# Layer 0 row gathers on the Pool queue: two in flight, one semaphore per slot, chunk-ready signalling moved to the end of each chunk

A Trainium2 kernel in raw Bass, reviewed for correctness before it was run.

## The reference

~~~python
import numpy as np
import jax
import jax.numpy as jnp
def _softmax(x, axis=-1):
    return jax.nn.softmax(x, axis=axis)
def _gelu(x):
    return jax.nn.gelu(x, approximate=True)
def _silu(x):
    return jax.nn.silu(x)
def _sigmoid(x):
    return jax.nn.sigmoid(x)
def _layernorm(x, axis=-1, eps=1e-05):
    m = jnp.mean(x, axis=axis, keepdims=True)
    v = jnp.var(x, axis=axis, keepdims=True)
    return (x - m) / jnp.sqrt(v + eps)
def _scatter_add(tgt, idx, src, axis=0):
    return tgt.at[idx].add(src)
def _segment_sum(src, seg, n):
    return jax.ops.segment_sum(src, seg, n)
kernel_name = 'mk_gnn_resnorm_d2_gnn_r8_3ecc0a'
def setup_inputs(seed: int=0):
    np.random.seed(seed)
    _w = jnp.asarray
    def _rec_inputs():
        import jax
        import jax.numpy as jnp
        _gk = jax.random.key(seed)
        x = -0.000202 + 1 * jax.random.normal(jax.random.fold_in(_gk, 1), (6250, 128), jnp.float32)
        _s = jax.random.randint(jax.random.fold_in(_gk, 2), (100000,), 0, 6250, jnp.int32)
        _d = jax.random.randint(jax.random.fold_in(_gk, 3), (100000,), 0, 6250, jnp.int32)
        _loop = jnp.arange(6250, dtype=jnp.int32)
        src = jnp.concatenate([_s, _d, _loop])
        dst = jnp.concatenate([_d, _s, _loop])
        _o = jnp.argsort(dst, stable=True)
        src = src[_o]
        dst = dst[_o]
        edge_attr_128 = -4.21973e-05 + 0.999841 * jax.random.normal(jax.random.fold_in(_gk, 11), (206250, 128), jnp.float32)
        edge_attr_16 = 0.000196303 + 1.00016 * jax.random.normal(jax.random.fold_in(_gk, 12), (206250, 16), jnp.float32)
        edge_weight1 = jax.random.uniform(jax.random.fold_in(_gk, 14), (206250, 1), jnp.float32, 0.0, 0.999999)
        return (x, src, dst, edge_attr_128, edge_attr_16, edge_weight1)
    x, src, dst, edge_attr_128, edge_attr_16, edge_weight1 = _rec_inputs()
    def _L0_gnn_setup():
        import jax, jax.numpy as jnp
        import numpy as np
        H, C = (4, 32)
        NEG_SLOPE = 0.2
        LN_EPS = 1e-05
        N_NODES = 6250
        N_EDGES = 200000
        IN_CH = 128
        EDGE_DIM = 16
        key = jax.random.key(seed)
        ks = jax.random.split(key, 10)
        sc = 0.1
        return {'x': jax.random.normal(ks[0], (N_NODES, IN_CH), jnp.float32), 'edge_index': jax.random.randint(ks[1], (2, N_EDGES), 0, N_NODES, jnp.int32), 'edge_attr': jax.random.normal(ks[2], (N_EDGES, EDGE_DIM), jnp.float32), 'W_lin': jax.random.normal(ks[3], (H * C, IN_CH), jnp.float32) * sc, 'W_edge': jax.random.normal(ks[4], (H * C, EDGE_DIM), jnp.float32) * sc, 'att_src': jax.random.normal(ks[5], (1, H, C), jnp.float32) * sc, 'att_dst': jax.random.normal(ks[6], (1, H, C), jnp.float32) * sc, 'att_edge': jax.random.normal(ks[7], (1, H, C), jnp.float32) * sc, 'bias': jnp.zeros((H * C,), jnp.float32), 'ln_gamma': jnp.ones((H * C,), jnp.float32), 'ln_beta': jnp.zeros((H * C,), jnp.float32)}
    _L0_gnn_all = _L0_gnn_setup()
    _L0_gnn_in = {k: v for k, v in _L0_gnn_all.items() if k in ('W_lin', 'W_edge', 'att_src', 'att_dst', 'att_edge', 'bias', 'ln_gamma', 'ln_beta')}
    del _L0_gnn_all
    def _L1_gnn_setup():
        import jax, jax.numpy as jnp
        import numpy as np
        N_NODES = 6250
        N_EDGES = 75000
        HIDDEN = 128
        N_HEADS = 8
        HEAD_DIM = HIDDEN // N_HEADS
        key = jax.random.key(seed)
        ks = jax.random.split(key, 7)
        x = jax.random.normal(ks[0], (N_NODES, HIDDEN), dtype=jnp.float32)
        w_ij = jax.random.normal(ks[1], (N_EDGES, HIDDEN), dtype=jnp.float32)
        edge_index = jax.random.randint(ks[2], (2, N_EDGES), 0, N_NODES, dtype=jnp.int64)
        cutoff = jax.random.uniform(ks[3], (N_EDGES, 1), dtype=jnp.float32)
        scale = 1.0 / np.sqrt(HIDDEN)
        Wq = jax.random.normal(ks[4], (HIDDEN, HIDDEN), dtype=jnp.float32) * scale
        Wk = jax.random.normal(ks[5], (HIDDEN, HIDDEN), dtype=jnp.float32) * scale
        Wv = jax.random.normal(ks[6], (HIDDEN, HIDDEN), dtype=jnp.float32) * scale
        return {'x': x, 'w_ij': w_ij, 'edge_index': edge_index, 'cutoff': cutoff, 'Wq': Wq, 'Wk': Wk, 'Wv': Wv}
    _L1_gnn_all = _L1_gnn_setup()
    _L1_gnn_in = {k: v for k, v in _L1_gnn_all.items() if k in ('Wq', 'Wk', 'Wv')}
    del _L1_gnn_all
    return {'x': x, 'src': src, 'dst': dst, 'edge_attr_128': edge_attr_128, 'edge_attr_16': edge_attr_16, 'edge_weight1': edge_weight1, 'L0_gnn_W_lin': _L0_gnn_in['W_lin'], 'L0_gnn_W_edge': _L0_gnn_in['W_edge'], 'L0_gnn_att_src': _L0_gnn_in['att_src'], 'L0_gnn_att_dst': _L0_gnn_in['att_dst'], 'L0_gnn_att_edge': _L0_gnn_in['att_edge'], 'L0_gnn_bias': _L0_gnn_in['bias'], 'L0_gnn_ln_gamma': _L0_gnn_in['ln_gamma'], 'L0_gnn_ln_beta': _L0_gnn_in['ln_beta'], 'L1_gnn_Wq': _L1_gnn_in['Wq'], 'L1_gnn_Wk': _L1_gnn_in['Wk'], 'L1_gnn_Wv': _L1_gnn_in['Wv']}
def reference(x, src, dst, edge_attr_128, edge_attr_16, edge_weight1, L0_gnn_W_lin, L0_gnn_W_edge, L0_gnn_att_src, L0_gnn_att_dst, L0_gnn_att_edge, L0_gnn_bias, L0_gnn_ln_gamma, L0_gnn_ln_beta, L1_gnn_Wq, L1_gnn_Wk, L1_gnn_Wv):
    import jax
    import jax.numpy as jnp
    def _L0_gnn_ref(x, edge_index, edge_attr, W_lin, W_edge, att_src, att_dst, att_edge, bias, ln_gamma, ln_beta):
        import jax, jax.numpy as jnp
        import numpy as np
        H, C = (4, 32)
        NEG_SLOPE = 0.2
        LN_EPS = 1e-05
        N_NODES = 6250
        N_EDGES = 200000
        IN_CH = 128
        EDGE_DIM = 16
        N = x.shape[0]
        src, dst = (edge_index[0], edge_index[1])
        xl = (x @ W_lin.T).reshape(N, H, C)
        ef = (edge_attr @ W_edge.T).reshape(-1, H, C)
        x_j = xl[src]
        x_i = xl[dst]
        alpha = (x_i * att_src).sum(-1) + (x_j * att_dst).sum(-1) + (ef * att_edge).sum(-1)
        alpha = jax.nn.leaky_relu(alpha, NEG_SLOPE)
        amax = jax.ops.segment_max(alpha, dst, num_segments=N)
        e = jnp.exp(alpha - amax[dst])
        denom = jax.ops.segment_sum(e, dst, num_segments=N)
        alpha = e / (denom[dst] + 1e-16)
        msg = x_j * alpha[..., None]
        out = jax.ops.segment_sum(msg, dst, num_segments=N)
        out = out.reshape(N, H * C) + bias
        out = out + x
        mu = out.mean(-1, keepdims=True)
        var = ((out - mu) ** 2).mean(-1, keepdims=True)
        out = (out - mu) / jnp.sqrt(var + LN_EPS) * ln_gamma + ln_beta
        return jax.nn.elu(out)
    def _L1_gnn_ref(x, w_ij, edge_index, cutoff, Wq, Wk, Wv):
        import jax, jax.numpy as jnp
        import numpy as np
        N_NODES = 6250
        N_EDGES = 75000
        HIDDEN = 128
        N_HEADS = 8
        HEAD_DIM = HIDDEN // N_HEADS
        n = x.shape[0]
        q = (x @ Wq.T).reshape(n, N_HEADS, HEAD_DIM)
        k = (x @ Wk.T).reshape(n, N_HEADS, HEAD_DIM)
        v = (x @ Wv.T).reshape(n, N_HEADS, HEAD_DIM)
        src = edge_index[0]
        dst = edge_index[1]
        q_i = q[dst]
        k_j = k[src]
        v_j = v[src]
        w = w_ij.reshape(-1, N_HEADS, HEAD_DIM)
        alpha = jnp.sum(q_i * w * k_j, axis=-1) / jnp.sqrt(jnp.float32(HEAD_DIM))
        alpha = alpha * cutoff
        msgs = alpha[..., None] * v_j
        out = jax.ops.segment_sum(msgs, dst, num_segments=n)
        return out.reshape(n, HIDDEN)
    edge_index = jnp.stack([src, dst])
    x = _layernorm(x + _L0_gnn_ref(x, edge_index, edge_attr_16, L0_gnn_W_lin, L0_gnn_W_edge, L0_gnn_att_src, L0_gnn_att_dst, L0_gnn_att_edge, L0_gnn_bias, L0_gnn_ln_gamma, L0_gnn_ln_beta), axis=-1)
    x = _layernorm(x + _L1_gnn_ref(x, edge_attr_128, edge_index, edge_weight1, L1_gnn_Wq, L1_gnn_Wk, L1_gnn_Wv), axis=-1)
    return x
_drawn_inputs = setup_inputs
def setup_inputs(seed=0):
    import zlib
    import numpy as np
    out = dict(_drawn_inputs(seed))
    spreads = {'L0_gnn_bias': (0.0, 0.1), 'L0_gnn_ln_gamma': (1.0, 0.2), 'L0_gnn_ln_beta': (0.0, 0.1)}
    factors = {}
    for name, (base, spread) in spreads.items():
        noise = np.random.default_rng([zlib.crc32(name.encode()), seed]).standard_normal(out[name].shape)
        drawn = base * np.exp(spread * noise) if base else spread * noise
        out[name] = jnp.asarray(drawn.astype(out[name].dtype))
    for name, factor in factors.items():
        out[name] = (out[name] * factor).astype(out[name].dtype)
    return out
~~~

## The kernel before

This version passed the check below.

Parts that the change does not touch are left out, as marked.

~~~python
import numpy as np
import concourse.bass as bass
from concourse import mybir
F32 = mybir.dt.float32
BF16 = mybir.dt.bfloat16
I32 = mybir.dt.int32
ALU = mybir.AluOpType
ACT = mybir.ActivationFunctionType
AX = mybir.AxisListType
P = 128
NODES, FEAT = 6250, 128
EDGES = 206250
HEADS0, HEADS1 = 4, 8
EDGE_DIM = 16
GROUP = 8
CHUNK_GROUPS = 12
CHUNK_TILES = GROUP * CHUNK_GROUPS
RUNS = P // HEADS0
RUN = CHUNK_TILES * P // RUNS
RUN_TILES = RUN // P
TILES = -(-EDGES // P)
CHUNKS = -(-TILES // CHUNK_TILES)
TILES0 = CHUNKS * CHUNK_TILES
GROUPS0 = TILES0 // GROUP
GROUPS1 = -(-TILES // GROUP)
LAST_TILES = TILES - (CHUNKS - 1) * CHUNK_TILES
LAST_GROUPS = -(-LAST_TILES // GROUP)
NODE_BLOCKS = -(-(NODES + P) // P)
NODE_ROWS = NODE_BLOCKS * P
XROW = FEAT + HEADS0
PARTS = 3
BATCH = 5
BATCHES = NODE_BLOCKS // BATCH
RING_COLS = 2 * CHUNK_TILES * XROW
LN_EPS = 1e-5
SLOPE = 0.2
NEG = -1e30
assert GROUP * EDGE_DIM == P and CHUNKS % 2 == 1 and BATCHES % 2 == 0
assert RUN_TILES * RUNS == CHUNK_TILES and LAST_GROUPS % 2 == 0
def counter(eng, name):
    reg = eng.alloc_register(name)
    eng.reg_mov(reg, 0)
    return reg
def window_starts(eng, regs, base_row, first_group, pass_no):
    eng.reg_load(regs, base_row[0:1, bass.DynSlice(first_group, len(regs))])
    out = []
    for reg in regs:
        eng.reg_add(reg, reg, pass_no * P)
        eng.reg_alu(reg, reg, NODES, op=ALU.min)
        out.append(eng.snap(reg, min_val=0, max_val=NODES))
    return out
def wait_here(eng, sem, value, gate):
    eng.wait_ge(sem, value)
    eng.sem_inc(gate, 1)
def program(nc, xT, xpad, src_idx0, src_idx1, dst_tile, dst_row, dst_runs, base_rep, last_rep, base_row,
            ea_turned, ea, ew, w_linT, w_lin, att, w_edge, att_edge, wqkvT, rows, ident, iota, node_of, own_tile, sel, sel_parts, fold,
            out):
    S = nc.alloc_semaphore
    def sb(name, shape, dt=F32):
        return nc.alloc_sbuf_tensor(name, shape, dt).ap()
    x_table = nc.dram_tensor("x_table", [NODE_ROWS, XROW], F32, kind="Internal").ap()
    ai_table = nc.dram_tensor("ai_table", [NODE_ROWS, 3 * HEADS0], BF16, kind="Internal").ap()
    q_table = nc.dram_tensor("q_table", [NODE_ROWS, FEAT], F32, kind="Internal").ap()
    kv_table = nc.dram_tensor("kv_table", [NODE_ROWS, 2 * FEAT], F32, kind="Internal").ap()
    ident_sb = sb("ident_sb", [P, P])
    iota_sb = sb("iota_sb", [P, P])
    iota_pass = sb("iota_pass", [P, P])
    sel_sb = sb("sel_sb", [P, P])
    fold_sb = sb("fold_sb", [PARTS * HEADS0, HEADS0])
    sel_parts_sb = sb("sel_parts_sb", [P, PARTS * HEADS0])
    drel = sb("drel", [P, TILES0])
    base_sb = sb("base_sb", [1, GROUPS0], I32)
    passes_sb = sb("passes_sb", [P, 1], I32)
    sumT = sb("sumT", [P, NODE_ROWS])
    denT = sb("denT", [PARTS * HEADS0, NODE_ROWS])
    we_att = sb("we_att", [P, GROUP * HEADS0])
    base_f = sb("base_f", [P, GROUPS0])
    node_col = sb("node_col", [P, 1])
    node_pass = sb("node_pass", [P, 1])
    ring = sb("ring", [P, RING_COLS])
    x1_rows = ring[:, RING_COLS - NODE_ROWS:]
    work = sb("work", [P, 5 * GROUP * P])
    idx0 = [sb(f"idx{i}", [P, CHUNK_TILES], I32) for i in range(2)]
    idx0_in = [S(f"idx_in{i}") for i in range(2)]
    psum = nc.alloc_psum_tensor("psum", [P, 8 * 512], F32).ap()
    bank = [psum[:, i * 512:(i + 1) * 512] for i in range(4)]
# ... lines 87 to 105 left out
    AI = NODE_BLOCKS * HEADS0
# ... lines 107 to 121 left out
    PIECE_PAIRS = 5
    PIECES = NODE_BLOCKS // (2 * PIECE_PAIRS)
    PIECE_NODES = 2 * PIECE_PAIRS * P
    LOADS = ((0, 1), (1, 3), (3, PIECES))
    assert PIECES * PIECE_NODES == NODE_ROWS and at + 4 * AI <= RING_COLS
    pair_ps = [psum[:, (2 + j) * 512:(2 + j) * 512 + 2 * W0] for j in range(PIECE_PAIRS)]
    with nc.Block() as block:
# ... lines 129 to 146 left out
        def _(pool):
            for to, of in ((dst_i, dst_tile), (base_i, base_rep), (last_i, last_rep), (base_sb, base_row)):
                pool.dma_start(to, of).then_inc(ints_in, 16)
            for to, of in ((ident_sb, ident), (iota_sb, iota), (sel_sb, sel), (sel_parts_sb, sel_parts), (fold_sb, fold), (node_col, node_of)):
                pool.dma_start(to, of).then_inc(consts_in, 16)
            pool.dma_start(idx0[0], src_idx0[0, :, :]).then_inc(idx0_in[0], 16)
            pool.memset(denT, 0.0)
            pool.wait_ge(consts_in, 96)
# ... lines 155 to 173 left out
        def _(act):
            act.sem_inc(rows_copied, PIECE_PAIRS)
            for i in range(PIECES):
                for j in range(PIECE_PAIRS):
# ... lines 178 to 182 left out
        def _(dve):
            dve.sem_inc(ai_made, PIECE_PAIRS)
            dve.memset(sumT, 0.0)
            dve.wait_ge(weights_in, 96)
# ... lines 187 to 216 left out
            dve.drain()
            dve.tensor_scalar(passes_sb, passes_sb, 7, None, ALU.arith_shift_right)
            dve.drain()
            dve.tensor_scalar(passes_sb, passes_sb, 1, None, ALU.add)
    shared = dict(
        x_table=x_table, ai_table=ai_table, q_table=q_table, kv_table=kv_table, xpad=xpad,
        src_idx0=src_idx0, src_idx1=src_idx1, dst_row=dst_row, dst_runs=dst_runs, ea_turned=ea_turned,
        ea=ea, ew=ew, wqkvT=wqkvT, rows=rows, out=out, ident_sb=ident_sb, iota_sb=iota_sb,
        iota_pass=iota_pass, node_col=node_col, node_pass=node_pass, sel_sb=sel_sb, sel_parts_sb=sel_parts_sb, fold_sb=fold_sb,
        drel=drel, base_f=base_f, base_sb=base_sb, passes_sb=passes_sb, sumT=sumT, denT=denT,
        we_att=we_att, ring=ring, idx0=idx0, idx0_in=idx0_in, x1_rows=x1_rows, work=work, psum=psum, bank=bank, wide=wide)
    layer0(nc, S, sb, shared)
    between(nc, S, sb, shared)
    layer1(nc, S, sb, shared)
    final(nc, S, sb, shared)
def layer0(nc, S, sb, shared):
    k = shared
    GP = GROUP * P
    onehot = [k["work"][:, u * GP:(u + 1) * GP].rearrange("p (t n) -> p t n", t=GROUP) for u in range(2)]
    message = [k["work"][:, (2 + u) * GP:(3 + u) * GP].rearrange("p (t f) -> p t f", t=GROUP) for u in range(2)]
    onehotT = [k["work"][:, 4 * GP + u * GP // 2:4 * GP + (u + 1) * GP // 2].bitcast(BF16) for u in range(2)]
    dst_all = [sb(f"dst_all{i}", [P, GP], I32) for i in range(2)]
    ea_pair = [sb(f"ea_pair{i}", [P, 2, P]) for i in range(2)]
    idx = k["idx0"]
    runs_dst = sb("runs_dst", [P, RUN + 2], I32)
    ai_win = [sb(f"ai_win{i}", [P, 3 * HEADS0], BF16) for i in range(2)]
    zeros = sb("zeros", [P, CHUNK_TILES * HEADS0], BF16)
    score = sb("score", [P, HEADS0, CHUNK_TILES])
    ex = score
    ex_parts = sb("ex_parts", [P, CHUNK_TILES, PARTS, HEADS0], BF16)
    ex_group = [sb(f"ex_group{i}", [P, GROUP, PARTS, HEADS0], BF16) for i in range(2)]
    onehot_bf = [sb(f"onehot_bf{i}", [P, GROUP, P], BF16) for i in range(2)]
    edge_change = sb("edge_change", [P, RUN + 1])
    ahead = sb("ahead", [P, RUN])
    back = sb("back", [P, RUN])
    cols = sb("cols", [P, 8])
    rowbuf = sb("rowbuf", [1, 5 * P])
    carry = sb("carry", [1, HEADS0])
    x_rows = k["ring"][:, 0:2 * CHUNK_TILES * XROW].rearrange("p (t w) -> p t w", w=XROW)
    scores_ps = k["bank"][0][:, 0:CHUNK_TILES * HEADS0]
    runs_ps = k["bank"][1][:, 0:RUN]
    small_ps = k["bank"][2]
    den_ps = [k["bank"][3 - u][0:PARTS * HEADS0, 0:P] for u in range(2)]
    sum_ps = [k["wide"][1][:, u * 512:u * 512 + P] for u in range(2)]
    idx_in = k["idx0_in"]
    gathered = [S(f"gathered{i}") for i in range(2)]
    chunk_ready = S("chunk_ready")
    rows_released = S("rows_released")
    ea_in = [S(f"ea_in{i}") for i in range(2)]
    ea_used = S("ea_used")
    ai_in = [S(f"ai_in{i}") for i in range(2)]
    dst_in = [S(f"dst_in{i}") for i in range(2)]
    dst_used = S("dst_used")
    onehotT_made = S("onehotT_made")
    scores_added = S("scores_added")
    runs_in = S("runs_in")
    runs_used = S("runs_used")
    onehot_made = S("onehot_made")
    onehot_bf_made = S("onehot_bf_made")
    msg_made = S("msg_made")
    summed = S("summed")
    scores_summed = S("scores_summed")
    zeros_set = S("zeros_set")
    dve_to_pe = S("dve_to_pe")
    pe_to_dve = S("pe_to_dve")
    shifted = S("shifted")
    exp_done = S("exp_done")
    exT_done = S("exT_done")
    ex_copied = S("ex_copied")
    pe_gate = S("pe_gate")
    pool_gate = S("pool_gate")
    dve_gate = S("dve_gate")
    HALF = CHUNK_GROUPS // 2
    STEPS = 5
    run_ends = [ahead[:, RUN - 1:RUN], cols[:, 0:1], cols[:, 1:2]]
    with nc.Block() as block:
        @block.sync
        def _(sp):
            passes = sp.value_load(k["passes_sb"][0:1, 0:1], min_val=1, max_val=NODE_BLOCKS)
            visit = counter(sp, "sp_visit0")
            regs = [sp.alloc_register(f"sp_base0{u}") for u in range(2)]
            with sp.Fori(0, CHUNKS) as s:
                sp.wait_ge(runs_used, s + 1)
                sp.dma_start(runs_dst, k["dst_runs"][bass.DynSlice(s, 1), :, :].rearrange("o p n -> (o p) n"))\
                  .then_inc(runs_in, 16)
                with sp.Fori(0, HALF // 2) as g:
                    for u in range(2):
                        n = s * HALF + 2 * g + u
                        sp.wait_ge(ea_used, n + 1)
                        sp.dma_start(ea_pair[u], k["ea_turned"][bass.DynSlice(2 * n, 2), :, :].rearrange("g p e -> p g e"))\
                          .then_inc(ea_in[u], 16)
                with sp.Fori(0, passes) as r:
                    with sp.Fori(0, HALF) as g:
                        v = sp.snap(visit)
                        first_group = s * CHUNK_GROUPS + 2 * g
                        starts = window_starts(sp, regs, k["base_sb"], first_group, r)
                        for u in range(2):
                            sp.wait_ge(dst_used, 2 * v + u + 1)
                            sp.dma_start(dst_all[u], k["dst_row"][0:1, bass.DynSlice((first_group + u) * GP, GP)]
                                         .to_broadcast([P, GP])).then_inc(dst_in[u], 16)
                            sp.wait_ge(scores_added, 2 * v + u + 1)
                            sp.dma_start(ai_win[u], k["ai_table"][bass.DynSlice(starts[u], P), :]).then_inc(ai_in[u], 16)
                        sp.reg_add(visit, visit, 1)
        @block.gpsimd
        def _(pool):
            ALL = 16 * CHUNK_TILES
            def chunk(h, nth, s, tiles, before, following):
                wait_here(pool, idx_in[h], 16 * (nth + 1), pool_gate)
                wait_here(pool, rows_released, s + 1, pool_gate)
                for t in range(tiles):
                    pool.indirect_dma_start(x_rows[:, h * CHUNK_TILES + t, :], None, k["x_table"],
                                            bass.IndirectOffsetOnAxis(idx[h][:, t:t + 1], 0))\
                        .then_inc(gathered[h], 16)
                    if t == 4:
                        if before is not None:
                            pool.wait_ge(gathered[1 - h], before)
                            pool.sem_inc(chunk_ready, 1)
                        if following is not None:
                            pool.dma_start(idx[1 - h], k["src_idx0"][bass.DynSlice(following, 1), :, :]
                                           .rearrange("o p n -> (o p) n")).then_inc(idx_in[1 - h], 16)
            chunk(0, 0, 0, CHUNK_TILES, None, 1)
            PAIRS = CHUNKS // 2 - 1
            with pool.Fori(0, PAIRS) as i:
                chunk(1, i, 2 * i + 1, CHUNK_TILES, ALL * (i + 1), 2 * i + 2)
                chunk(0, i + 1, 2 * i + 2, CHUNK_TILES, ALL * (i + 1), 2 * i + 3)
            chunk(1, PAIRS, CHUNKS - 2, CHUNK_TILES, ALL * (PAIRS + 1), CHUNKS - 1)
            chunk(0, PAIRS + 1, CHUNKS - 1, LAST_TILES, ALL * (PAIRS + 1), None)
            pool.wait_ge(gathered[0], ALL * (PAIRS + 1) + 16 * LAST_TILES)
            pool.sem_inc(chunk_ready, 1)
        @block.tensor
        def _(pe):
            passes = pe.value_load(k["passes_sb"][0:1, 0:1], min_val=1, max_val=NODE_BLOCKS)
            d_visit = counter(pe, "pe_d_visit0")
            c_visit = counter(pe, "pe_c_visit0")
            def open_scores(s):
                pe.matmul(scores_ps, zeros[:, 0:P], zeros, start=True, stop=False)
                for g in range(CHUNK_GROUPS):
                    if g % 2 == 0:
                        pe.wait_ge(ea_in[g // 2 % 2], 16 * (s * (HALF // 2) + g // 4 + 1))
                    last = pe.matmul(scores_ps[:, g * GROUP * HEADS0:(g + 1) * GROUP * HEADS0],
                                     ea_pair[g // 2 % 2][:, g % 2, :], k["we_att"], start=False, stop=False)
                    if g % 2 == 1:
                        last.then_inc(ea_used, 1)
            def scores_group(d, g):
                pe.wait_ge(onehotT_made, d * CHUNK_GROUPS + g + 1)
                pe.wait_ge(ai_in[g % 2], 16 * (d * HALF + g // 2 + 1))
                for t in range(GROUP):
                    at = (g * GROUP + t) * HEADS0
                    for part in range(PARTS):
                        last = pe.matmul(scores_ps[:, at:at + HEADS0], onehotT[g % 2][:, t * P:(t + 1) * P],
                                         ai_win[g % 2][:, part * HEADS0:(part + 1) * HEADS0],
                                         start=False, stop=False)
                last.then_inc(scores_added, 1)
            def close_scores():
                pe.matmul(scores_ps, zeros[:, 0:P], zeros, start=False, stop=True).then_inc(scores_summed, 1)
            def maxima(s):
                pe.wait_ge(dve_to_pe, STEPS * s + 1)
                for t in range(RUN_TILES):
                    last = pe.transpose(runs_ps[:, t * P:(t + 1) * P],
                                        score.rearrange("p h (c t) -> p (h c) t", t=RUN_TILES)[:, :, t], k["ident_sb"])
                last.then_inc(pe_to_dve, 1)
                pe.wait_ge(dve_to_pe, STEPS * s + 2)
                for c in range(3):
                    last = pe.transpose(small_ps[0:1, c * P:(c + 1) * P], run_ends[c], k["ident_sb"])
                last.then_inc(pe_to_dve, 1)
                wait_here(pe, dve_to_pe, STEPS * s + 3, pe_gate)
                pe.transpose(small_ps[:, 400:401], rowbuf[0:1, 3 * P:4 * P], k["ident_sb"][0:1, 0:1]).then_inc(pe_to_dve, 1)
                pe.wait_ge(dve_to_pe, STEPS * s + 4)
                pe.transpose(small_ps[0:1, 0:P], back[:, 0:1], k["ident_sb"]).then_inc(pe_to_dve, 1)
                wait_here(pe, dve_to_pe, STEPS * s + 5, pe_gate)
                pe.transpose(small_ps[:, 402:403], rowbuf[0:1, 3 * P:4 * P], k["ident_sb"][0:1, 0:1]).then_inc(pe_to_dve, 1)
                pe.wait_ge(exp_done, s + 1)
                for t in range(RUN_TILES):
                    pe.transpose(runs_ps[:, t * P:(t + 1) * P], ahead[:, t * P:(t + 1) * P], k["ident_sb"])
                pe.matmul(small_ps[:, 404:405], k["sel_sb"], cols[:, 5:6], start=True, stop=True)
# ... lines 392 to 410 left out
            close_scores()
            with pe.Fori(0, CHUNKS - 1) as s:
                maxima(s)
                open_scores(s + 1)
# ... lines 415 to 421 left out
                close_scores()
            maxima(CHUNKS - 1)
            with pe.Fori(0, passes) as r:
                c = pe.snap(c_visit)
                for g in range(LAST_GROUPS):
                    sums_group(c, g)
                pe.reg_add(c_visit, c_visit, LAST_GROUPS)
        @block.scalar
        def _(act):
            passes = act.value_load(k["passes_sb"][0:1, 0:1], min_val=1, max_val=NODE_BLOCKS)
            group = counter(act, "act_group0")
            def chunk(s, groups):
                act.wait_ge(shifted, s + 1)
                act.activation(ahead, back, ACT.Exp)
                act.activation(cols[:, 5:6], cols[:, 4:5], ACT.Exp).then_inc(exp_done, 1)
                act.wait_ge(exT_done, s + 1)
                act.activation(ex.rearrange("p h (c t) -> p (h c) t", t=RUN_TILES),
                               runs_ps.rearrange("p (t q) -> p q t", t=RUN_TILES), ACT.Copy).then_inc(ex_copied, 1)
                with act.Fori(0, passes) as r:
                    with act.Fori(0, groups // 2) as g:
# ... lines 442 to 449 left out
                        act.reg_add(group, group, 2)
            with act.Fori(0, CHUNKS - 1) as s:
                chunk(s, CHUNK_GROUPS)
            chunk(CHUNKS - 1, LAST_GROUPS)
        @block.vector
        def _(dve):
# ... lines 456 to 458 left out
            regs = [dve.alloc_register(f"dve_base0{u}") for u in range(2)]
            before = dve.alloc_register("dve_base_before0")
            dve.memset(zeros, 0.0).then_inc(zeros_set, 1)
            dve.memset(carry, NEG)
            dve.memset(cols, 0.0)
            for credit, n in ((rows_released, 2), (ea_used, 2), (dst_used, 2), (scores_added, 2), (runs_used, 1),
                              (summed, 2)):
                dve.sem_inc(credit, n)
            def first_pass():
                dve.drain()
# ... lines 469 to 471 left out
            def next_pass():
                dve.drain()
                for numbers in (k["node_pass"], k["iota_pass"]):
                    dve.tensor_scalar(numbers, numbers, float(P), None, ALU.add)
                dve.drain()
            def scores_onehot(u, v, group):
# ... lines 478 to 482 left out
            def maxima(s):
# ... lines 484 to 486 left out
                dve.drain()
                dve.tensor_scalar(edge_change, edge_change, NEG, None, ALU.mult)
                dve.drain()
                dve.tensor_reduce(out=cols[:, 0:1], in_=edge_change[:, 0:RUN], axis=AX.X, op=ALU.min)
                dve.tensor_reduce(out=cols[:, 1:2], in_=edge_change[:, 1:RUN + 1], axis=AX.X, op=ALU.min)
                dve.wait_ge(scores_summed, s + 1)
                dve.wait_ge(chunk_ready, s + 1)
                dve.tensor_tensor(out=score.rearrange("p h t -> p t h"),
                                  in0=scores_ps.rearrange("p (t h) -> p t h", h=HEADS0),
                                  in1=x_rows[:, bass.DynSlice((s % 2) * CHUNK_TILES, CHUNK_TILES), FEAT:XROW],
                                  op=ALU.add)
                dve.drain()
# ... lines 499 to 513 left out
                dve.memset(by_head(pen)[:, :, 0:1], 2 * NEG)
                dve.memset(by_head(pen_back)[:, :, RUNS - 1:RUNS], 2 * NEG)
                dve.drain()
                dve.tensor_tensor_scan(over, pen, ends, 0.0, ALU.add, ALU.max)
                dve.drain()
                dve.tensor_copy(by_head(into)[:, :, 1:RUNS], by_head(over)[:, :, 0:RUNS - 1])
                dve.tensor_copy(by_head(into)[:, :, 0:1], carry3).then_inc(dve_to_pe, 1)
                dve.drain()
                dve.tensor_copy(carry3, by_head(over)[:, :, RUNS - 1:RUNS])
                dve.wait_ge(pe_to_dve, 5 * s + 3)
                dve.tensor_copy(cols[:, 2:3], small_ps[:, 400:401])
# ... lines 525 to 533 left out
                dve.drain()
                dve.tensor_copy(by_head(into)[:, :, 0:RUNS - 1], by_head(over)[:, :, 1:RUNS])
                dve.memset(by_head(into)[:, :, RUNS - 1:RUNS], 2 * NEG).then_inc(dve_to_pe, 1)
                dve.wait_ge(pe_to_dve, 5 * s + 5)
                dve.tensor_copy(cols[:, 3:4], small_ps[:, 402:403])
# ... lines 539 to 542 left out
                dve.drain()
                dve.tensor_scalar(cols[:, 4:5], cols[:, 4:5], 0.0, None, ALU.min)
                dve.tensor_tensor(out=back, in0=runs_ps, in1=back, op=ALU.subtract).then_inc(shifted, 1)
                dve.reg_load(regs[0], k["base_sb"][0:1, bass.DynSlice(s * CHUNK_GROUPS, 1)])
# ... lines 547 to 562 left out
            def make(u, s, tile):
                dve.tensor_tensor(out=onehot[u], in0=k["iota_pass"].unsqueeze(1).to_broadcast([P, GROUP, P]),
                                  in1=k["drel"][:, bass.DynSlice(s * CHUNK_TILES + tile, GROUP)].unsqueeze(2)
                                  .to_broadcast([P, GROUP, P]), op=ALU.is_equal).then_inc(onehot_made, 1)
                dve.tensor_tensor(
                    out=message[u].rearrange("p t (h f) -> p t h f", h=HEADS0),
                    in0=x_rows[:, bass.DynSlice((s % 2) * CHUNK_TILES + tile, GROUP), 0:FEAT]
                    .rearrange("p t (h f) -> p t h f", h=HEADS0),
                    in1=ex[:, :, bass.DynSlice(tile, GROUP)].rearrange("p h t -> p t h").unsqueeze(3)
# ... lines 572 to 578 left out
            def messages(s, groups, more):
                first_pass()
                with dve.Fori(0, passes) as r:
                    def pair(g, first):
# ... lines 583 to 588 left out
                        else:
                            dve.drain()
                        if not first:
                            add(1, dve.snap(before, min_val=0, max_val=NODES), 2 * v - 1)
                        make(1, s, tile + GROUP)
                        if more:
# ... lines 595 to 597 left out
                        starts = window_starts(dve, regs, k["base_sb"], s * CHUNK_GROUPS + 2 * g, r)
                        dve.reg_mov(before, starts[1])
                        add(0, starts[0], 2 * v)
                        dve.reg_add(c_visit, c_visit, 1)
# ... lines 602 to 606 left out
                    dve.drain()
                    add(1, dve.snap(before, min_val=0, max_val=NODES), 2 * dve.snap(c_visit) - 1)
                    next_pass()
                dve.drain().then_inc(rows_released, 1)
            first_pass()
            with dve.Fori(0, passes) as r:
# ... lines 613 to 617 left out
                next_pass()
            with dve.Fori(0, CHUNKS - 1) as s:
                maxima(s)
                messages(s, CHUNK_GROUPS, True)
            maxima(CHUNKS - 1)
            messages(CHUNKS - 1, LAST_GROUPS, False)
def between(nc, S, sb, shared):
    k = shared
    B = BATCH * FEAT
    DEN = PARTS * HEADS0
# ... lines 628 to 647 left out
    minus_one = part(1)
    assert cut[0] <= RING_COLS - NODE_ROWS
    x1 = k["x1_rows"]
    turned_ps = [k["psum"][:, 2 * 512:4 * 512], k["wide"][0]]
# ... lines 652 to 677 left out
    with nc.Block() as block:
# ... lines 679 to 695 left out
        def _(pool):
# ... lines 697 to 699 left out
            pool.wait_ge(w_in, 32)
            def add_bias(u, nth):
                pool.wait_ge(bias_in[u], 16 * (nth + 1))
                pool.tensor_tensor(out=blocks(x_bias[u]), in0=blocks(x_bias[u]), in1=bias, op=ALU.add)\
                    .then_inc(bias_added, 1)
            def take_one_off(u, nth):
                pool.wait_ge(xb_in[u], 16 * (nth + 1))
                pool.tensor_tensor(out=x_in[u], in0=x_in[u], in1=minus_one.to_broadcast([P, B]), op=ALU.add)\
                    .then_inc(one_off, 1)
# ... lines 709 to 771 left out
        def _(act):
# ... lines 773 to 795 left out
            def tables(u, n, times_written):
                if times_written is not None:
                    act.wait_ge(qkv_out[u], 32 * times_written)
                for b in range(BATCH):
# ... lines 800 to 814 left out
            for u in range(2):
                batch(1 - u, u + 1, 3)
                tables(u, u, None)
            with act.Fori(1, BATCHES // 2 - 2) as i:
                for u in range(2):
# ... lines 820 to 828 left out
        def _(dve):
            dve.sem_inc(sums_used, 2)
            dve.sem_inc(scaled, 2)
            dve.sem_inc(x_used, 1)
            dve.sem_inc(qkv_copied, 2)
            def first_sums(u, n):
                dve.wait_ge(sums_turned, n + 1)
                dve.tensor_scalar(rden, dn_ps[u], 1e-16, None, ALU.add)
                dve.drain()
                dve.reciprocal(rden, rden)
# ... lines 839 to 848 left out
            def first_norm(u, n):
# ... lines 850 to 858 left out
                dve.tensor_tensor(out=blocks(y[u]), in0=blocks(y[u]), in1=beta, op=ALU.add).then_inc(affine_made, 1)
            def second_sums(u, n, nth):
                dve.wait_ge(exp_made, n + 1)
                dve.wait_ge(one_off, n + 1)
# ... lines 863 to 868 left out
                spread(dve, blocks(y_second[u]), stats[1], mv[1], rstd[1 + u])
                dve.tensor_scalar(less[u], mv[1][:, :, 0], -1.0, None, ALU.mult).then_inc(less_made, 1)
            first_sums(0, 0)
            first_norm(0, 0)
# ... lines 873 to 882 left out
def spread(dve, y, stats, mv, rstd):
# ... lines 884 to 888 left out
    dve.drain()
    return dve.tensor_scalar(rstd, mv[:, :, 1], LN_EPS, None, ALU.add)
def layer1(nc, S, sb, shared):
    k = shared
    GP = GROUP * P
    SLOTS = 4
# ... lines 895 to 903 left out
    message = [tiles3(part(GP)) for _ in range(2)]
    idx = [part(GROUP).bitcast(I32) for _ in range(SLOTS)]
    alpha = part(GROUP * HEADS1)
    edge_w = part(GROUPS1 * GROUP)
    assert cut[0] <= RING_COLS - NODE_ROWS
    onehot = [tiles3(k["work"][:, u * GP:(u + 1) * GP]) for u in range(SLOTS)]
    onehotT = k["work"][:, 4 * GP:5 * GP]
# ... lines 911 to 913 left out
    edge_w_in = S("edge_w_in")
    idx_in = [S(f"idx1_in{i}") for i in range(SLOTS)]
    kv_in = [S(f"kv_in{i}") for i in range(SLOTS)]
    w_in = [S(f"w1_in{i}") for i in range(SLOTS)]
# ... lines 918 to 925 left out
    summed = S("summed1")
    pool_gate = S("pool1_gate")
    sp_gate = S("sp1_gate")
    ROUNDS = -(-GROUPS1 // SLOTS)
    LAST_ROUND = GROUPS1 - (ROUNDS - 1) * SLOTS
    assert LAST_ROUND == 2 and ROUNDS > 2
    def counters(eng, name):
        return [counter(eng, f"{name}_{what}1") for what in ("groups", "rounds", "full_rounds")]
# ... lines 934 to 941 left out
    with nc.Block() as block:
        @block.sync
        def _(sp):
# ... lines 945 to 947 left out
            def one_round(i, groups, r):
                n0, _ = values(sp, counts)
                starts = window_starts(sp, regs, k["base_sb"], SLOTS * i, r)
                for j in range(groups):
                    sp.wait_ge(msg_made, n0 + j + 1)
                    sp.dma_start(idx[j], k["src_idx1"][bass.DynSlice(SLOTS * i + j, 1), :, :]
                                 .rearrange("o p n -> (o p) n")).then_inc(idx_in[j], 16)
                    sp.dma_start(q_win[j], k["q_table"][bass.DynSlice(starts[j], P), :]).then_inc(q_in[j], 16)
                    sp.dma_start(w[j], k["ea"][bass.DynSlice((SLOTS * i + j) * GP, GP), :]
# ... lines 957 to 964 left out
        def _(pool):
            passes = pool.value_load(k["passes_sb"][0:1, 0:1], min_val=1, max_val=NODE_BLOCKS)
            counts = counters(pool, "pool")
            LAG = 3
            def one_round(groups, first):
                n0, uses = values(pool, counts)
                for j in range(groups):
                    wait_here(pool, msg_made, n0 + j + 1, pool_gate)
                    wait_here(pool, idx_in[j], 16 * (uses[j] + 1), pool_gate)
                    for t in range(GROUP):
                        pool.indirect_dma_start(kv[j][:, t, :], None, k["kv_table"],
                                                bass.IndirectOffsetOnAxis(idx[j][:, t:t + 1], 0))\
                            .then_inc(kv_in[j], 16)
                        if t == LAG and j:
                            arrived(j - 1, uses[j - 1] + 1)
                        elif t == LAG and not first:
                            arrived(SLOTS - 1, uses[SLOTS - 1])
                count_round(pool, counts, groups)
            def arrived(j, times):
                wait_here(pool, kv_in[j], times * (16 * GROUP), pool_gate)
                pool.sem_inc(kv_ready, 1)
            with pool.Fori(0, passes) as r:
                wait_here(pool, msg_made, values(pool, counts)[0] + SLOTS, pool_gate)
                one_round(SLOTS, True)
                with pool.Fori(1, ROUNDS - 1) as i:
# ... lines 990 to 993 left out
        def _(pe):
            passes = pe.value_load(k["passes_sb"][0:1, 0:1], min_val=1, max_val=NODE_BLOCKS)
            counts = counters(pe, "pe")
            def turn(n, j):
# ... lines 998 to 1000 left out
                last.then_inc(onehot_turned, 1)
            def spread(n, j, nth):
                pe.wait_ge(onehotT_made, n + 1)
                pe.wait_ge(q_in[j], 16 * (nth + 1))
                pe.wait_ge(q_used, n + 1)
                for t in range(GROUP):
# ... lines 1007 to 1033 left out
        def _(act):
            passes = act.value_load(k["passes_sb"][0:1, 0:1], min_val=1, max_val=NODE_BLOCKS)
            group = counter(act, "act_group1")
            act.wait_ge(idx_in[0], 16)
            act.dma_start(edge_w, k["ew"]).then_inc(edge_w_in, 16)
            with act.Fori(0, passes) as r:
# ... lines 1040 to 1046 left out
        def _(dve):
            passes = dve.value_load(k["passes_sb"][0:1, 0:1], min_val=1, max_val=NODE_BLOCKS)
            counts = counters(dve, "dve")
            regs = [dve.alloc_register(f"dve_base1{u}") for u in range(SLOTS)]
            before = dve.alloc_register("dve_base_before1")
            for credit, n in ((q_spread, 1), (q_used, 2), (msg_made, SLOTS)):
                dve.sem_inc(credit, n)
            dve.memset(k["sumT"], 0.0)
            dve.tensor_copy(k["iota_pass"], k["iota_sb"])
            dve.drain()
            dve.wait_ge(edge_w_in, 16)
            def make_onehot(i, j):
                dve.tensor_tensor(out=onehot[j], in0=k["iota_pass"].unsqueeze(1).to_broadcast([P, GROUP, P]),
                                  in1=k["drel"][:, bass.DynSlice(i * GROUP, GROUP)].unsqueeze(2)
                                  .to_broadcast([P, GROUP, P]), op=ALU.is_equal).then_inc(onehot_made, 1)
            def messages(i, n, j, nth):
                dve.wait_ge(w_in[j], 16 * (nth + 1))
                dve.wait_ge(kv_ready, n + 1)
                dve.tensor_tensor(out=prod, in0=kv[j][:, :, 0:FEAT], in1=w[j], op=ALU.mult)
# ... lines 1066 to 1087 left out
            def one_round(i, groups, first, r):
                n0, uses = values(dve, counts)
                starts = window_starts(dve, regs, k["base_sb"], SLOTS * i, r)
                for j in range(groups):
# ... lines 1092 to 1094 left out
                    if j:
                        add(n0 + j - 1, j - 1, starts[j - 1])
                    elif not first:
                        add(n0 - 1, SLOTS - 1, dve.snap(before, min_val=0, max_val=NODES))
                dve.reg_mov(before, starts[groups - 1])
                count_round(dve, counts, groups)
            with dve.Fori(0, passes) as r:
# ... lines 1102 to 1107 left out
                dve.drain()
                add(values(dve, counts)[0] - 1, LAST_ROUND - 1, dve.snap(before, min_val=0, max_val=NODES))
                dve.drain()
                dve.tensor_scalar(k["iota_pass"], k["iota_pass"], float(P), None, ALU.add)
                dve.drain()
def final(nc, S, sb, shared):
    k = shared
    B = BATCH * FEAT
# ... lines 1116 to 1131 left out
    with nc.Block() as block:
        @block.scalar
        def _(act):
            def copy(u, n):
                act.activation(sT[u], k["sumT"][:, bass.DynSlice(n * B, B)], ACT.Copy).then_inc(copied, 1)
            def batch(u, n, times_written, more):
# ... lines 1138 to 1140 left out
                act.wait_ge(rstd_made, n + 1)
                if times_written is not None:
                    act.wait_ge(written[u], 16 * times_written)
                for b in range(BATCH):
# ... lines 1145 to 1149 left out
            for u in range(2):
                batch(u, u, None, True)
            with act.Fori(1, BATCHES // 2 - 1) as i:
                for u in range(2):
# ... lines 1154 to 1176 left out
        def _(dve):
            dve.sem_inc(added, 2)
            dve.sem_inc(made, 2)
            with dve.Fori(0, BATCHES // 2) as i:
                for u in range(2):
# ... lines 1182 to 1188 left out
                    spread(dve, blocks(y[u]), blocks(stats[u]), means, rstd[u])
                    dve.tensor_scalar(less[u], means[:, :, 0], -1.0, None, ALU.mult).then_inc(var_made, 1)
        @block.sync
        def _(sp):
# ... lines 1193 to 1200 left out
def kernel(x, src, dst, edge_attr_128, edge_attr_16, edge_weight1, L0_gnn_W_lin, L0_gnn_W_edge,
# ... lines 1202 to 1215 left out
    xpad = np.concatenate([x, np.zeros((NODE_ROWS - NODES, FEAT), f32)])
    per_chunk = dst_p.reshape(CHUNKS, RUNS, RUN)
    around = np.concatenate([np.array([-1], i32), dst_p, np.array([-1], i32)])
    runs = np.stack([around[n * RUN:n * RUN + RUN + 2] for n in range(CHUNKS * RUNS)])
    dst_runs = np.tile(runs.reshape(CHUNKS, 1, RUNS, RUN + 2), (1, HEADS0, 1, 1)).reshape(CHUNKS, P, RUN + 2)
# ... lines 1221 to 1229 left out
    arrays = {
# ... lines 1231 to 1243 left out
        "w_edge": np.tile(np.asarray(L0_gnn_W_edge), (1, GROUP)), "att_edge": by_head(L0_gnn_att_edge),
# ... lines 1245 to 1252 left out
        "fold": np.tile(np.eye(HEADS0, dtype=f32), (PARTS, 1)),
        "sel_parts": np.tile(sel4, (1, PARTS)),
# ... lines 1255 to 1257 left out
    args = {name: nc.dram_tensor(f"{name}_dram", list(a.shape), mybir.dt.from_np(a.dtype), kind="ExternalInput").ap()
            for name, a in arrays.items()}
    args["out"] = nc.dram_tensor("out_dram", [NODE_ROWS, FEAT], F32, kind="ExternalOutput").ap()
# ... lines 1261 to 1264 left out
~~~

## The change

The change bounds how many indirect gathers of `x_table` rows the Pool queue has outstanding in layer 0. Gathers alternate between two semaphores by tile parity, and a gather is issued only after the previous one on its semaphore has fully landed, so each semaphore counts one transfer at a time. Each chunk now waits for its own last gathers and raises `chunk_ready` itself, where the following chunk used to do this at its fifth tile. The prefetch of the next index block stays at tile 4.

~~~diff
--- before.py
+++ after.py
@@ -35,9 +35,9 @@
 LN_EPS = 1e-5
 SLOPE = 0.2
 NEG = -1e30
 assert GROUP * EDGE_DIM == P and CHUNKS % 2 == 1 and BATCHES % 2 == 0
-assert RUN_TILES * RUNS == CHUNK_TILES and LAST_GROUPS % 2 == 0
+assert RUN_TILES * RUNS == CHUNK_TILES and LAST_GROUPS % 2 == 0 and CHUNK_TILES % 2 == 0 and LAST_TILES % 2 == 0
 def counter(eng, name):
     reg = eng.alloc_register(name)
     eng.reg_mov(reg, 0)
     return reg
@@ -258,9 +258,10 @@
     small_ps = k["bank"][2]
     den_ps = [k["bank"][3 - u][0:PARTS * HEADS0, 0:P] for u in range(2)]
     sum_ps = [k["wide"][1][:, u * 512:u * 512 + P] for u in range(2)]
     idx_in = k["idx0_in"]
-    gathered = [S(f"gathered{i}") for i in range(2)]
+    IN_FLIGHT = 2
+    gathered = [S(f"gathered{i}") for i in range(IN_FLIGHT)]
     chunk_ready = S("chunk_ready")
     rows_released = S("rows_released")
     ea_in = [S(f"ea_in{i}") for i in range(2)]
     ea_used = S("ea_used")
@@ -318,32 +319,34 @@
                             sp.dma_start(ai_win[u], k["ai_table"][bass.DynSlice(starts[u], P), :]).then_inc(ai_in[u], 16)
                         sp.reg_add(visit, visit, 1)
         @block.gpsimd
         def _(pool):
-            ALL = 16 * CHUNK_TILES
-            def chunk(h, nth, s, tiles, before, following):
+            EACH = 16 * CHUNK_TILES // IN_FLIGHT
+            def landed(u, value):
+                wait_here(pool, gathered[u], value, pool_gate)
+            def chunk(h, nth, s, tiles, following):
                 wait_here(pool, idx_in[h], 16 * (nth + 1), pool_gate)
                 wait_here(pool, rows_released, s + 1, pool_gate)
                 for t in range(tiles):
+                    u = t % IN_FLIGHT
+                    if t >= IN_FLIGHT:
+                        landed(u, EACH * s + 16 * (t // IN_FLIGHT))
                     pool.indirect_dma_start(x_rows[:, h * CHUNK_TILES + t, :], None, k["x_table"],
                                             bass.IndirectOffsetOnAxis(idx[h][:, t:t + 1], 0))\
-                        .then_inc(gathered[h], 16)
-                    if t == 4:
-                        if before is not None:
-                            pool.wait_ge(gathered[1 - h], before)
-                            pool.sem_inc(chunk_ready, 1)
-                        if following is not None:
-                            pool.dma_start(idx[1 - h], k["src_idx0"][bass.DynSlice(following, 1), :, :]
-                                           .rearrange("o p n -> (o p) n")).then_inc(idx_in[1 - h], 16)
-            chunk(0, 0, 0, CHUNK_TILES, None, 1)
+                        .then_inc(gathered[u], 16)
+                    if t == 4 and following is not None:
+                        pool.dma_start(idx[1 - h], k["src_idx0"][bass.DynSlice(following, 1), :, :]
+                                       .rearrange("o p n -> (o p) n")).then_inc(idx_in[1 - h], 16)
+                for u in range(IN_FLIGHT):
+                    landed(u, EACH * s + 16 * (tiles // IN_FLIGHT))
+                pool.sem_inc(chunk_ready, 1)
+            chunk(0, 0, 0, CHUNK_TILES, 1)
             PAIRS = CHUNKS // 2 - 1
             with pool.Fori(0, PAIRS) as i:
-                chunk(1, i, 2 * i + 1, CHUNK_TILES, ALL * (i + 1), 2 * i + 2)
-                chunk(0, i + 1, 2 * i + 2, CHUNK_TILES, ALL * (i + 1), 2 * i + 3)
-            chunk(1, PAIRS, CHUNKS - 2, CHUNK_TILES, ALL * (PAIRS + 1), CHUNKS - 1)
-            chunk(0, PAIRS + 1, CHUNKS - 1, LAST_TILES, ALL * (PAIRS + 1), None)
-            pool.wait_ge(gathered[0], ALL * (PAIRS + 1) + 16 * LAST_TILES)
-            pool.sem_inc(chunk_ready, 1)
+                chunk(1, i, 2 * i + 1, CHUNK_TILES, 2 * i + 2)
+                chunk(0, i + 1, 2 * i + 2, CHUNK_TILES, 2 * i + 3)
+            chunk(1, PAIRS, CHUNKS - 2, CHUNK_TILES, CHUNKS - 1)
+            chunk(0, PAIRS + 1, CHUNKS - 1, LAST_TILES, None)
         @block.tensor
         def _(pe):
             passes = pe.value_load(k["passes_sb"][0:1, 0:1], min_val=1, max_val=NODE_BLOCKS)
             d_visit = counter(pe, "pe_d_visit0")
~~~

## The check

The check is the build for the chip, then a run in the instruction-level simulator with its race detector on. The run must end, and the outputs must be finite and agree with the reference within bounds. The ways it can end:

A. it passes
B. a data race: two accesses to the same memory (SBUF, PSUM or DRAM) that nothing orders, a PSUM bank conflict among them
C. a semaphore race: a wait that different increments can meet, or an increment or clear that is not ordered with a wait and can change what the wait sees
D. deadlock or hang: instructions wait on each other for ever, whether the build finds the cycle, the simulator stops, or the run times out
E. NaN or inf turns up in an output or on the way
F. wrong values: finite, but they differ from the reference by more than the check allows
G. a read of memory that was never written or still holds another tile's data, or an access out of bounds
H. the build refuses the kernel: no space, an operand or instruction that the hardware rules do not allow, or a check of the builder such as low-precision accumulation
I. the chip stops the program with an error

## The review, before the run

Sizes: `TILES` is 1612, `CHUNK_TILES` 96, `CHUNKS` 17, `LAST_TILES` 76 and `PAIRS` 7. The Pool therefore runs chunk 0, chunks 1 to 14 in the loop, then chunks 15 and 16. Both new assertion terms hold, since 96 and 76 are even.

**`gathered[u]` counts.** `EACH` is 16·96/2 = 768, and every full chunk puts 48 gathers on each semaphore. Before tile t the code waits for `EACH * s + 16 * (t // IN_FLIGHT)`. At that point exactly t//2 gathers of this chunk have been issued on u, so the wait demands every increment issued so far.
- Tile 2 of chunk 0 waits for 16 on `gathered[0]`, and tile 95 waits for 752 on `gathered[1]`. The closing wait is for 768 on both.
- Chunk 16 starts from 12288 and closes at 12288 + 16·38 = 12896. All sixteen earlier chunks are full, so the base is exact.
- Tiles 0 and 1 have no wait, but the previous chunk closed both semaphores.

At most one transfer is ever outstanding per semaphore. The Trainium skill's DMA page warns that two in-flight DMAs sharing a semaphore can satisfy a wait early, and asks for one semaphore per slot. This code follows that.

**`x_rows`.** The Pool's DMAs write half h = s % 2, and DVE reads it in `maxima` and `make`. The overwrite is ordered by `wait_here(pool, rows_released, s + 1, pool_gate)`. DVE gives 2 credits, then one per chunk through `dve.drain().then_inc(rows_released, 1)`, so chunk s starts after `messages(s - 2)`. The read is ordered by `chunk_ready`, raised after both `landed` waits; DVE waits for `s + 1`. There is one increment per chunk, 17 in all, from one engine.

**Deadlock.** Raising `chunk_ready` at the end of chunk s removes its dependence on chunk s+1 getting started. Chunk 1 runs on credit. Chunk 2 needs `messages(0)`, which needs `chunk_ready` at 1, and chunk 0 has already given that. Chunk 16 needs `rows_released` at 17, which is 2 + 15, reached after `messages(14)`; chunk 14 is complete by then. No gather waits on work behind it in the Pool stream.

**`idx` reuse.** At tile 4 of chunk s the Pool overwrites `idx[1 - h]`, last read by the gathers of chunk s-1. Those all landed before chunk s began, so the deleted wait on `gathered[1 - h]` is subsumed. `idx_in[1 - h]` still gets one load per use. The `nth` arguments are unchanged and match: `idx_in[0]` takes its first 16 from the setup load, and `idx_in[1]` from chunk 0.

**End of block.** The last chunk waits on both semaphores, so no gather is in flight when `between` reuses `ring`. Tiles 76 to 95 of half 0 keep chunk 14's rows, as before the change.

**Build.** The semaphore count is unchanged. Wait values such as `768 * (2 * i + 1) + 16 * k` have the same affine form as the existing `ALL * (i + 1)` and `STEPS * s + 1`. The largest value, 12896, is below the 13504 that the old code used. `pool_gate` rises by roughly 1650 over the block and nothing waits on it in the code shown.

**Numerics and shapes.** Sources, destinations and index columns of the gathers are unchanged. Lower gather overlap costs time only.

**Least trusted place.** The unrolled Pool loop body now holds about 96 distinct register-held wait values. If the builder kept every one live, it could run short of registers. Each is used by the two adjacent parities and is then dead, and the PE loop already carries dozens of such values, so this looks safe. A second, smaller doubt is an omitted line that still uses `gathered` by half, but the visible consumer, `maxima`, uses only `chunk_ready`.

Chances: A 91%, B 2%, C 1%, D 2%, E 0.5%, F 0.5%, G 0.5%, H 2%, I 0.5%.

Forecast: A

## The result

The version passed the check. It also gave the right result on a Trainium2 chip.

## An earlier try

An earlier version of this change failed with a semaphore race:

~~~text
SemaphoreRace: Pool (I-552) waits for semaphore $116 gathered0 >= 16, which can be met by Pool (I-547) (incremented it to 16) and also by Pool (I-550) (incremented it to 32): on hardware the wait may pass after either.
~~~

From that version to this one:

~~~diff
--- before.py
+++ after.py
@@ -30,19 +30,19 @@
 XROW = FEAT + HEADS0
 PARTS = 3
 BATCH = 5
 BATCHES = NODE_BLOCKS // BATCH
 RING_COLS = 2 * CHUNK_TILES * XROW
 LN_EPS = 1e-5
 SLOPE = 0.2
 NEG = -1e30
 assert GROUP * EDGE_DIM == P and CHUNKS % 2 == 1 and BATCHES % 2 == 0
-assert RUN_TILES * RUNS == CHUNK_TILES and LAST_GROUPS % 2 == 0
+assert RUN_TILES * RUNS == CHUNK_TILES and LAST_GROUPS % 2 == 0 and CHUNK_TILES % 2 == 0 and LAST_TILES % 2 == 0
 def counter(eng, name):
     reg = eng.alloc_register(name)
     eng.reg_mov(reg, 0)
     return reg
 def window_starts(eng, regs, base_row, first_group, pass_no):
     eng.reg_load(regs, base_row[0:1, bass.DynSlice(first_group, len(regs))])
     out = []
     for reg in regs:
         eng.reg_add(reg, reg, pass_no * P)
@@ -253,19 +253,20 @@
     rowbuf = sb("rowbuf", [1, 5 * P])
     carry = sb("carry", [1, HEADS0])
     x_rows = k["ring"][:, 0:2 * CHUNK_TILES * XROW].rearrange("p (t w) -> p t w", w=XROW)
     scores_ps = k["bank"][0][:, 0:CHUNK_TILES * HEADS0]
     runs_ps = k["bank"][1][:, 0:RUN]
     small_ps = k["bank"][2]
     den_ps = [k["bank"][3 - u][0:PARTS * HEADS0, 0:P] for u in range(2)]
     sum_ps = [k["wide"][1][:, u * 512:u * 512 + P] for u in range(2)]
     idx_in = k["idx0_in"]
-    gathered = [S(f"gathered{i}") for i in range(2)]
+    IN_FLIGHT = 2
+    gathered = [S(f"gathered{i}") for i in range(IN_FLIGHT)]
     chunk_ready = S("chunk_ready")
     rows_released = S("rows_released")
     ea_in = [S(f"ea_in{i}") for i in range(2)]
     ea_used = S("ea_used")
     ai_in = [S(f"ai_in{i}") for i in range(2)]
     dst_in = [S(f"dst_in{i}") for i in range(2)]
     dst_used = S("dst_used")
     onehotT_made = S("onehotT_made")
     scores_added = S("scores_added")
@@ -313,45 +314,44 @@
                         for u in range(2):
                             sp.wait_ge(dst_used, 2 * v + u + 1)
                             sp.dma_start(dst_all[u], k["dst_row"][0:1, bass.DynSlice((first_group + u) * GP, GP)]
                                          .to_broadcast([P, GP])).then_inc(dst_in[u], 16)
                             sp.wait_ge(scores_added, 2 * v + u + 1)
                             sp.dma_start(ai_win[u], k["ai_table"][bass.DynSlice(starts[u], P), :]).then_inc(ai_in[u], 16)
                         sp.reg_add(visit, visit, 1)
         @block.gpsimd
         def _(pool):
-            ALL = 16 * CHUNK_TILES
-            IN_FLIGHT = 2
-            def chunk(h, nth, s, tiles, before, following):
+            EACH = 16 * CHUNK_TILES // IN_FLIGHT
+            def landed(u, value):
+                wait_here(pool, gathered[u], value, pool_gate)
+            def chunk(h, nth, s, tiles, following):
                 wait_here(pool, idx_in[h], 16 * (nth + 1), pool_gate)
                 wait_here(pool, rows_released, s + 1, pool_gate)
                 for t in range(tiles):
+                    u = t % IN_FLIGHT
                     if t >= IN_FLIGHT:
-                        wait_here(pool, gathered[h], ALL * nth + 16 * (t - IN_FLIGHT + 1), pool_gate)
+                        landed(u, EACH * s + 16 * (t // IN_FLIGHT))
                     pool.indirect_dma_start(x_rows[:, h * CHUNK_TILES + t, :], None, k["x_table"],
                                             bass.IndirectOffsetOnAxis(idx[h][:, t:t + 1], 0))\
-                        .then_inc(gathered[h], 16)
-                    if t == 4:
-                        if before is not None:
-                            pool.wait_ge(gathered[1 - h], before)
-                            pool.sem_inc(chunk_ready, 1)
-                        if following is not None:
-                            pool.dma_start(idx[1 - h], k["src_idx0"][bass.DynSlice(following, 1), :, :]
-                                           .rearrange("o p n -> (o p) n")).then_inc(idx_in[1 - h], 16)
-            chunk(0, 0, 0, CHUNK_TILES, None, 1)
+                        .then_inc(gathered[u], 16)
+                    if t == 4 and following is not None:
+                        pool.dma_start(idx[1 - h], k["src_idx0"][bass.DynSlice(following, 1), :, :]
+                                       .rearrange("o p n -> (o p) n")).then_inc(idx_in[1 - h], 16)
+                for u in range(IN_FLIGHT):
+                    landed(u, EACH * s + 16 * (tiles // IN_FLIGHT))
+                pool.sem_inc(chunk_ready, 1)
+            chunk(0, 0, 0, CHUNK_TILES, 1)
             PAIRS = CHUNKS // 2 - 1
             with pool.Fori(0, PAIRS) as i:
-                chunk(1, i, 2 * i + 1, CHUNK_TILES, ALL * (i + 1), 2 * i + 2)
-                chunk(0, i + 1, 2 * i + 2, CHUNK_TILES, ALL * (i + 1), 2 * i + 3)
-            chunk(1, PAIRS, CHUNKS - 2, CHUNK_TILES, ALL * (PAIRS + 1), CHUNKS - 1)
-            chunk(0, PAIRS + 1, CHUNKS - 1, LAST_TILES, ALL * (PAIRS + 1), None)
-            pool.wait_ge(gathered[0], ALL * (PAIRS + 1) + 16 * LAST_TILES)
-            pool.sem_inc(chunk_ready, 1)
+                chunk(1, i, 2 * i + 1, CHUNK_TILES, 2 * i + 2)
+                chunk(0, i + 1, 2 * i + 2, CHUNK_TILES, 2 * i + 3)
+            chunk(1, PAIRS, CHUNKS - 2, CHUNK_TILES, CHUNKS - 1)
+            chunk(0, PAIRS + 1, CHUNKS - 1, LAST_TILES, None)
         @block.tensor
         def _(pe):
             passes = pe.value_load(k["passes_sb"][0:1, 0:1], min_val=1, max_val=NODE_BLOCKS)
             d_visit = counter(pe, "pe_d_visit0")
             c_visit = counter(pe, "pe_c_visit0")
             def open_scores(s):
                 pe.matmul(scores_ps, zeros[:, 0:P], zeros, start=True, stop=False)
                 for g in range(CHUNK_GROUPS):
                     if g % 2 == 0:
~~~

## Which parts matter

Each of these was run through the same check:

- the change without its part at lines 39 to 39 (from `assert RUN_TILES * RUNS == CHUNK_TILES and LAST_GROUPS % 2 == 0`) of the kernel before: passed the check

## Why

The change bounds gathers in flight on the Pool queue. The earlier try shows what makes this hard.

**The gather wait.** The earlier try kept one semaphore per half of `x_rows`. Before tile t it waited for `ALL * nth + 16 * (t - IN_FLIGHT + 1)` on `gathered[h]`. In chunk 0 at tile 2 that is 16, the value in the tool message. By then tiles 0 and 1 have both been issued, and both increment `gathered0`, one to 16 and the other to 32. The tool said the wait "can be met by" either. The DMA page of the Trainium skill gives the hardware reason: a transfer's 16 counts come from up to 16 engines that finish independently. A later transfer can therefore fill an earlier one's count.

This version picks the semaphore with `u = t % IN_FLIGHT` and waits by `landed(u, EACH * s + 16 * (t // IN_FLIGHT))`. With `EACH` = 16·96/2 = 768, tile 2 of chunk 0 waits for 16 on `gathered[0]` when only tile 0 has incremented it. Tile 3 waits for 16 on `gathered[1]`, where only tile 1 counts. Each wait asks for everything issued so far on its semaphore, so only one set of increments can meet it. Within a chunk the bound is still two in flight; the counts are split by tile parity. At a chunk boundary the earlier try had no closing waits, so gathers of two chunks could overlap there.

**The chunk boundary.** Tiles 0 and 1 issue with no gather wait. They are safe because the previous chunk ends with `landed(u, EACH * s + 16 * (tiles // IN_FLIGHT))` for both values of `u`. The same two waits stand before `pool.sem_inc(chunk_ready, 1)`, so DVE's `dve.wait_ge(chunk_ready, s + 1)` orders its reads of `x_rows` after all the gathers. Raising `chunk_ready` before that loop would let DVE read rows still being written (not run).

**Even tile counts.** The formulas need each parity to receive the same number of gathers. Full chunks have 96 tiles and the last has 76. With 77 tiles, tile 76 would issue on `gathered[0]` after the wait for 38 gathers. The closing wait would ask for those same 38 and pass with tile 76 still in flight (not run). The extended assertion refuses such sizes. The run without it passed, as expected: the assertion only checks constants that already satisfy it.

**Index buffers.** The deleted `pool.wait_ge(gathered[1 - h], before)` preceded the load into `idx[1 - h]`. The previous chunk's closing waits now cover its readers before the new chunk starts.

**Row reuse.** `wait_here(pool, rows_released, s + 1, pool_gate)` still holds chunk s until DVE has released chunk s-2. Chunk 16 needs 17, which is two credits plus the fifteen releases through chunk 14. Every earlier `chunk_ready` is raised without waiting for that release, so no cycle forms.

The evidence does not separate the new waits from the moved `chunk_ready`: no run has one without the other. It gives no times. The earlier try reports only its first error, so it does not show whether a second stood behind it.

## On a chip

The simulator pass leaves open how the increments of overlapping gathers really arrive, since the skill's DMA page says a transfer's engines finish independently. The code limits this by keeping one transfer per semaphore, and the reported chip run gave the right result; one such run does not show every timing.

## The review in hindsight

The review was right, and the deciding step was its count of outstanding transfers: "At that point exactly t//2 gathers of this chunk have been issued on u, so the wait demands every increment issued so far." It followed this across the boundary with "Tiles 0 and 1 have no wait, but the previous chunk closed both semaphores." The first of those lines is what the earlier try fails: there, at tile 2 of chunk 0, two gathers had been issued on `gathered[0]` and the wait asked for only one of them.

It also carried the count through the short last chunk, from 12288 to 12896, and tied the reads to `chunk_ready`.

Its least trusted place was register pressure from the many wait values in the unrolled loop body. The build passed, so that closed. The more delicate point was the dependence on even tile counts. The review checked that 96 and 76 are even but did not say what an odd count would do: the closing wait would be one gather short, and `chunk_ready` could rise early (not run). That is an omission of explanation, not an error in the forecast.

## What to carry to other kernels

When a change caps the DMAs in flight, list at each wait the transfers already issued on that semaphore. If the wait asks for less than their total, and a later one was issued without first waiting for the counted ones to land, that later transfer can meet it; giving each in-flight slot its own semaphore, as here, avoids that. Then check where the slots restart: the transfers on every slot must be known to have landed before the ready signal and, to keep the cap, before the next batch's first unguarded issue on that slot; here the closing waits do this. If counts are split by tile number, check the short last batch too.
